# A change to a kernel

A Trainium2 kernel in raw Bass. Each change is traced through the code before it is run; then its result is given, and at the end why.

## The inputs

The reference program's inputs, by name, type and shape:

~~~text
x: float32 [1, 256, 256]
ctx_1024: float32 [1, 4096, 256]
mask_Bx1xS2_bk0: bool [1, 1, 4096]
mask_Bx1xSxS2_bf1: bool [1, 1, 256, 4096]
L0_xattn_W_out: float32 [256, 256]
L0_xattn_scale: float32 []
L0_xattn_log_C: float32 []
L0_attn_w_qkv: float32 [768, 256]
L0_attn_b_qkv: float32 [768]
L0_attn_qn_w: float32 [16]
L0_attn_kn_w: float32 [16]
L0_attn_w_proj: float32 [256, 256]
L0_attn_b_proj: float32 [256]
L0_ffn_weight: float32 [256, 256]
L1_xattn_Wq: float32 [256, 256]
L1_xattn_bq: float32 [256]
L1_xattn_Wk: float32 [256, 256]
L1_xattn_bk: float32 [256]
L1_xattn_Wv: float32 [256, 256]
L1_xattn_bv: float32 [256]
L1_xattn_Wo: float32 [256, 256]
L1_xattn_bo: float32 [256]
L1_attn_Wq: float32 [16, 64, 256]
L1_attn_bq: float32 [16, 64]
L1_attn_Wk: float32 [16, 64, 256]
L1_attn_bk: float32 [16, 64]
L1_attn_Wv: float32 [16, 64, 256]
L1_attn_bv: float32 [16, 64]
L1_attn_proj: float32 [1024, 256]
L1_ffn_g1: float32 [256]
L1_ffn_g2: float32 [256]
L1_ffn_Wq: float32 [256, 256]
L1_ffn_Wkc: float32 [64, 256]
L1_ffn_Wvc: float32 [64, 256]
L1_ffn_Wo: float32 [256, 256]
L1_ffn_Wr: float32 [8, 256]
L1_ffn_expert_bias: float32 [8]
L1_ffn_sW1: float32 [256, 256]
L1_ffn_sW2: float32 [256, 256]
L1_ffn_sW3: float32 [256, 256]
L1_ffn_eW1: float32 [8, 256, 256]
L1_ffn_eW2: float32 [8, 256, 256]
L1_ffn_eW3: float32 [8, 256, 256]
~~~

## The kernel

This version passes the check below. Parts that the changes do not touch are left out, as marked.

~~~python
from contextlib import ExitStack
import numpy as np
import concourse.bass as bass
from concourse import mybir
F32 = mybir.dt.float32
BF16 = mybir.dt.bfloat16
I32 = mybir.dt.int32
U8 = mybir.dt.uint8
ALU = mybir.AluOpType
ACT = mybir.ActivationFunctionType
AX = mybir.AxisListType
P = 128
S = 256
D = 256
S2 = 4096
H = 16
DH = D // H
# ... lines 18 to 48 left out
    def sem(self, name):
        if name not in self.sems:
            self.sems[name] = self.ctx.enter_context(self.nc.semaphore(name))
        return self.sems[name]
class Order:
    def __init__(self, eng, sem, count):
        self.eng, self.sem, self.count = eng, sem, count
# ... lines 56 to 60 left out
def allocate(k):
    nc = k.nc
    k.kd0 = nc.dram_tensor("k_parts_l0", [H, PARTS * DH, S2], BF16, kind="Internal").ap()
    k.kd1 = nc.dram_tensor("k_parts_l1", [H, PARTS * DH, S2], BF16, kind="Internal").ap()
    k.qd = nc.dram_tensor("q_parts", [2, PARTS, D, S], BF16, kind="Internal").ap()
    k.ps = k.ctx.enter_context(nc.psum_tensor("ps", [P, 8, 512], F32))
# ... lines 67 to 83 left out
    k.q_all = k.sb("q_all", [P, H, S], BF16)
# ... lines 85 to 122 left out
    k.w_proj0 = carve(H // 4 * D).rearrange("p (t n) -> p t n", t=H // 4)
# ... lines 124 to 143 left out
    k.head_mask = k.sb("head_mask", [P, P // DH])
    k.ones_sq = k.sb("ones_sq", [P, P])
    k.w_qkn = k.sb("w_qkn", [P, 2, DH])
    k.nmax = k.sb("nmax", [P, 2 * H])
    k.sums = k.sb("sums", [P, 2 * H])
    k.inv = k.sb("inv", [P, 2 * H])
# ... lines 150 to 159 left out
    k.q_mask = pf[:, 0:H * S].rearrange("p (h q) -> p h q", q=S)
    k.qk = pf[:, 4096:5120].rearrange("p (t n) -> p t n", t=QT)
    k.qk_sq = pf[:, 5120:6144].rearrange("p (t n) -> p t n", t=QT)
    k.kT_self = pf[:, 6144:6656].rearrange("p (t n) -> p t n", t=KT)
    k.v_self = pf[:, 6656:7680].rearrange("p (t h n) -> p t h n", t=KT, h=H)
# ... lines 165 to 189 left out
def layer_norm(k, dve, link, src, dst, done):
# ... lines 191 to 195 left out
    for t in range(QT):
        v.tensor_scalar(dst[:, t, :], src[:, t, :], k.ln_mv[:, t, 0:1], k.rs_y[:, t:t + 1],
                        ALU.subtract, ALU.mult).then_inc(done, 1)
def rsqrt(k, link, n):
    v, y, t = k.rs_v[:, 0:n], k.rs_y[:, 0:n], k.rs_t[:, 0:n]
    vec = k.nc.vector
    link(vec.tensor_scalar(y.bitcast(I32), v.bitcast(I32), -0.5, RSQRT_MAGIC, ALU.mult, ALU.add))
    for _ in range(3):
        link(vec.tensor_tensor(t, y, y, ALU.mult))
        link(vec.scalar_tensor_tensor(out=t, in0=t, scalar=-0.5, in1=v, op0=ALU.mult, op1=ALU.mult))
        link(vec.scalar_tensor_tensor(out=y, in0=t, scalar=1.5, in1=y, op0=ALU.add, op1=ALU.mult))
# ... lines 207 to 232 left out
def load_k_unit(k, sp, kd, h, half, slot, loaded):
    ks = slice(half * UNIT_KEYS, (half + 1) * UNIT_KEYS)
# ... lines 235 to 244 left out
def load_ctx_rows(k, eng, half):
    cols = slice(half * D // 2, (half + 1) * D // 2)
    eng.dma_start(k.v_rows[:, :, cols], k.i["ctx_1024"].rearrange("a (c p) d -> p (a c) d", p=P)[:, :, cols]
                  ).then_inc(k.sem(f"ctx_in{half}"), 16)
# ... lines 249 to 264 left out
def stage_prepare(k):
# ... lines 266 to 270 left out
    with nc.Block() as block:
# ... lines 272 to 298 left out
        def _(act):
# ... lines 300 to 312 left out
            a.activation(k.neg_cap[:, :], k.cap[:, :], ACT.Copy, scale=-1.0).then_inc(k.sem("cap"), 1)
            for n in range(n_blk + 1):
                if n < n_blk:
                    act.wait_ge(k.sem(f"ctxT_in{n}"), 16)
                    a.activation(parts[:, n, 0, :], blk[:, n], ACT.Copy).then_inc(k.sem("k0_hi"), 1)
                if n >= 1:
                    act.wait_ge(k.sem("k0_res"), n)
                    a.activation(parts[:, n - 1, 1, :], res[:, (n - 1) % 2], ACT.Copy).then_inc(k.sem("k0_mid"), 1)
        @block.vector
        def _(dve):
# ... lines 323 to 329 left out
            link(v.tensor_reduce(k.head_mask[:, :], k.ident[:, :].rearrange("p (j d) -> p j d", d=DH), AX.X, ALU.add))
            dve.wait_ge(k.sem("small_in"), 48)
            link(v.tensor_scalar(k.keep[:, :], k.keep_u8[:, :], -1.0, 1.0, ALU.mult, ALU.add))
# ... lines 333 to 336 left out
            link(v.tensor_scalar(k.q_f[:, :, :].rearrange("p c q -> p (c q)"), k.ps[:, 0, :], k.l0_scale[:, 0:1],
                                 1.0 / np.sqrt(DH), ALU.mult, ALU.mult))
# ... lines 339 to 355 left out
def stage_cross0(k):
# ... lines 357 to 368 left out
    with nc.Block() as block:
        @block.sync
        def _(sp):
# ... lines 372 to 403 left out
            with sp.Fori(1, H // 2 - 1) as it:
                body(it, True)
            body(H // 2 - 1, False)
            for j in range(2):
                sp.wait_ge(kd_out[j], 16 * PARTS * (H // 2))
            sp.wait_ge(k.sem("w2_in"), 16 * 15)
        @block.gpsimd
        def _(pool):
            g = nc.gpsimd
            def stage(h, b, fresh):
                if not fresh:
                    pool.wait_ge(s["pv"], 2 * h - 2)
                g.tensor_tensor(k.v_st[:, b, :, 0:DH], k.v_rows[:, :, bass.ds(h * DH, DH)],
                                k.keep[:, :].unsqueeze(2).to_broadcast([P, NCH, DH]), ALU.mult).then_inc(s["staged"], 1)
# ... lines 418 to 422 left out
            with pool.Fori(1, H // 2) as it:
# ... lines 424 to 426 left out
        def _(act):
            a = nc.scalar
            def body(it, first):
                for j in range(4):
# ... lines 431 to 437 left out
                    a.activation(probs[:, j % 2], probs[:, j % 2], ACT.Exp, bias=k.neg_cap[:, 0:1], scale=k.cap[:, 0:1]
                                 ).then_inc(s["exp"], 1)
            body(0, True)
            with act.Fori(1, H // 2) as it:
                body(it, False)
        @block.tensor
        def _(pe):
# ... lines 445 to 477 left out
            def project(it, j, first):
# ... lines 479 to 484 left out
                bank = 6 + j % 2
                if j < 2:
                    o = k.ps[:, bank, :]
# ... lines 488 to 490 left out
                else:
                    for m in range(2):
                        ch = 2 * (j - 2) + m
                        o = k.ps[:, bank, m * D:(m + 1) * D]
# ... lines 495 to 513 left out
            with pe.Fori(1, H // 2) as it:
                body(it, False)
            for c in range(4):
                pv(H // 2 - 1, 3, c, False)
            sel(H - 1, 1)
        @block.vector
        def _(dve):
# ... lines 521 to 552 left out
            def normalise(h, b):
# ... lines 554 to 557 left out
                v.tensor_tensor(k.o_nat[:, :, bass.ds(h * DH, DH)], o[:, :, 0:DH],
                                k.rec[:, b, :].unsqueeze(2).to_broadcast([P, QT, DH]), ALU.mult).then_inc(s["o_read"], 1)
# ... lines 560 to 576 left out
            with dve.Fori(1, H // 2) as it:
                body(it, False)
            copy_acc(H - 1, 1)
            normalise(H - 1, 1)
def rows_linear(k, src, n_k, w, bias, bank, done):
    t = k.nc.tensor
    for q in range(QT):
        o = k.ps[:, bank, q * D:(q + 1) * D]
# ... lines 585 to 658 left out
    scores(1)
    for n in range(n_pairs):
        if n + 2 < n_pairs:
            scores(n + 2)
        turn(n)
        if n >= 1:
            values(n - 1)
    values(n_pairs - 1)
def small_act(k, act, a):
    sc = k.nc.scalar
    s = {n: k.sem("small_" + n) for n in ("max", "exp", "PT", "PT_copied", "out")}
    def copy_turned(n):
        q = a.pairs[n][1]
        nk = a.tiles(q) * P
        act.wait_ge(s["PT"], a.base + n + 1)
        if n >= 2:
            act.wait_ge(s["out"], a.base + n - 1)
        sc.activation(k.sp_T[:, n % 2, :].rearrange("p (e m) -> p e m", e=2)[:, :, 0:nk],
                      k.ps[:, 2 + n % 2, :].rearrange("p (e m) -> p e m", e=2)[:, :, 0:nk], ACT.Copy).then_inc(s["PT_copied"], 1)
    for n, (h0, q) in enumerate(a.pairs):
        nk = a.tiles(q) * P
        act.wait_ge(s["max"], a.base + n + 1)
        if n >= 2:
            act.wait_ge(s["PT"], a.base + n - 1)
        for e in range(2):
            sc.activation(k.sp_rows[:, n % 2, e, 0:nk], k.ps[:, n % 2, e * S:e * S + nk], ACT.Exp,
                          bias=k.nmax[:, 2 * n + e:2 * n + e + 1],
                          accum_out=k.sums[:, 2 * n + e:2 * n + e + 1]).then_inc(s["exp"], 1)
        if n >= 1:
            copy_turned(n - 1)
    copy_turned(len(a.pairs) - 1)
def small_dve(k, dve, a):
    v = k.nc.vector
    s = {n: k.sem("small_" + n) for n in ("S", "max", "exp", "pn", "inv")}
    def row_max(n):
        q = a.pairs[n][1]
        nk = a.tiles(q) * P
        dve.wait_ge(s["S"], a.base + n + 1)
        v.tensor_reduce(k.nmax[:, 2 * n:2 * n + 2], k.ps[:, n % 2, :].rearrange("p (e m) -> p e m", e=2)[:, :, 0:nk],
                        AX.X, ALU.max, negate=True).then_inc(s["max"], 1)
    row_max(0)
    row_max(1)
    for n, (h0, q) in enumerate(a.pairs):
        nk = a.tiles(q) * P
        dve.wait_ge(s["exp"], 2 * (a.base + n + 1))
        v.reciprocal(k.inv[:, 2 * n:2 * n + 2], k.sums[:, 2 * n:2 * n + 2]).then_inc(s["inv"], 1)
        dve.wait_ge(s["inv"], a.base + n + 1)
        for e in range(2):
            v.tensor_scalar(k.sp_rows[:, n % 2, e, 0:nk], k.sp_rows[:, n % 2, e, 0:nk],
                            k.inv[:, 2 * n + e:2 * n + e + 1], None, ALU.mult).then_inc(s["pn"], 1)
        if n + 2 < len(a.pairs):
            row_max(n + 2)
def stage_self0(k):
    nc = k.nc
    vec, sc, t = nc.vector, nc.scalar, nc.tensor
    att = Small(k, H, False,
                q_of=lambda h, q: k.q_mask[:, h, q * P:(q + 1) * P],
                k_of=lambda h, nk: k.kT_self[:, h // 8, 0:nk],
                v_of=lambda h, c: k.v_self[:, c, h, :],
                out_of=lambda h, q, r: k.ps[32 * (h % 4):32 * (h % 4) + 32, 4 + h // 8, (h // 4 % 2) * S + q * P:(h // 4 % 2) * S + (q + 1) * P])
    with nc.Block() as block:
        @block.sync
        def _(sp):
            sp.dma_start(k.mask_u8, k.i["mask_Bx1xSxS2_bf1"].rearrange("a b (t p) n -> p (a b t) n", p=P)).then_inc(k.sem("d_mask_in"), 16)
        @block.gpsimd
        def _(pool):
            nc.gpsimd.memset(k.v_self[:, :, :, :], 0.0).then_inc(k.sem("b_v_z"), 1)
        @block.tensor
        def _(pe):
            update_pe(k, pe, "a", k.oT, KT, k.w_out0, True)
            pe.wait_ge(k.sem("a_xnT"), 1)
            for q in range(QT):
                for c in range(KT):
                    last = t.matmul(k.ps[:, 3 + q, :], k.xnT[:, c, q * P:(q + 1) * P], k.w_qkv0[:, c, 0:2 * D],
                                    start=(c == 0), stop=(c == KT - 1))
            last.then_inc(k.sem("b_qk"), 1)
            rows_linear(k, k.xnT, KT, k.w_qkv0[:, :, 2 * D:3 * D], None, 5, k.sem("b_v"))
            pe.wait_ge(k.sem("c_w_sum"), 1)
            t.matmul(k.ps[:, 7, 0:1], k.ones_sq[:, :], k.w_sum[:, :], start=True, stop=True).then_inc(k.sem("c_w_total"), 1)
            pe.wait_ge(k.sem("b_qkn"), QT)
# ... lines 739 to 745 stand in the diff
            pe.wait_ge(k.sem("b_qm_dve"), H // 2)
            pe.wait_ge(k.sem("b_qm_act"), H // 2)
            pe.wait_ge(k.sem("b_v_in"), QT)
            small_pe(k, pe, att)
            update_pe(k, pe, "b", k.oT_pad, 4, k.w_proj0, False, norm=False)
            pe.wait_ge(k.sem("c_aq"), 1)
            o = k.ps[:, 2, :].bitcast(BF16)
            for q in range(QT):
                for c in range(KT):
                    last = t.transpose(o[:, c * S + q * P:c * S + (q + 1) * P], k.a_q[:, q, c * P:(c + 1) * P], k.ident_bf[:, :])
            last.then_inc(k.sem("c_aqT_ps"), 1)
            pe.wait_ge(k.sem("c_aqT"), 1)
            rows_linear(k, k.a_qT, KT, k.w_tern, None, 3, k.sem("c_y"))
            pe.wait_ge(k.sem("c_xn"), QT)
            transpose_rows(k, k.xn, 2, k.sem("c_xnT_ps"))
        @block.scalar
        def _(act):
            act.wait_ge(k.sem("d_mask_in"), 16)
            for q in range(QT):
                sc.activation(k.mask_bias[:, q, :], k.mask_u8[:, q, :], ACT.Copy, scale=-MASKED, bias=MASKED,
                                     accum_out=k.mask_sum[:, q:q + 1]).then_inc(k.sem("d_bias"), 1)
            act.wait_ge(k.sem("b_qk_rows"), 1)
# ... lines 768 to 774 stand in the diff
            link = Order(dve, k.sem("dve_order"), k.dve_ordered).link
            update_dve(k, dve, link, "a", None, True)
            vec.tensor_reduce(k.w_sum[:, :], k.w_ffn0[:, :, :].rearrange("p t n -> p (t n)"), AX.X, ALU.add,
                              apply_absolute_value=True).then_inc(k.sem("c_w_sum"), 1)
            dve.wait_ge(k.sem("b_qk"), 1)
            vec.tensor_tensor(k.qk[:, :, :], k.ps[:, 3:5, :], k.b_qkv0[:, 0:2 * D].unsqueeze(1).to_broadcast([P, QT, 2 * D]), ALU.add).then_inc(k.sem("b_qk_rows"), 1)
            dve.wait_ge(k.sem("b_v"), 1)
            dve.wait_ge(k.sem("b_v_z"), 1)
            b_v = k.b_qkv0[:, 2 * D:3 * D].rearrange("p (h d) -> p h d", d=DH)
            for q in range(QT):
                vec.tensor_tensor(k.v_self[:, q, :, 0:DH], k.ps[:, 5, q * D:(q + 1) * D].rearrange("p (h d) -> p h d", d=DH), b_v,
                                  ALU.add).then_inc(k.sem("b_v_in"), 1)
            dve.wait_ge(k.sem("b_sq"), 1)
            link(vec.tensor_reduce(k.rs_v[:, :], k.qk_sq[:, :, :].rearrange("p t (h d) -> p (t h) d", d=DH), AX.X, ALU.add))
            link(vec.tensor_scalar(k.rs_v[:, :], k.rs_v[:, :], 1.0 / DH, 1e-6, ALU.mult, ALU.add))
            rsqrt(k, link, 64)
            link(vec.tensor_scalar(k.w_qkn[:, 0, :], k.w_qkn[:, 0, :], 1.0 / np.sqrt(DH), None, ALU.mult))
            heads = k.qk[:, :, :].rearrange("p t (h d) -> p (t h) d", d=DH)
            link(vec.tensor_tensor(heads, heads, k.rs_y[:, :].unsqueeze(2).to_broadcast([P, 4 * H, DH]), ALU.mult))
# ... lines 794 to 810 stand in the diff
            update_dve(k, dve, link, "b", k.b_proj0, False, norm=False)
            layer_norm(k, dve, link, k.x, k.xn, k.sem("c_xn0"))
            dve.wait_ge(k.sem("c_xn0"), QT)
            link(vec.tensor_reduce(k.a_scale[:, :], k.xn[:, :, :], AX.X, ALU.max, apply_absolute_value=True))
            link(vec.tensor_scalar(k.a_scale[:, :], k.a_scale[:, :], 1e-8, None, ALU.add))
            link(vec.reciprocal(k.a_inv[:, :], k.a_scale[:, :]))
            for q in range(QT):
                link(vec.tensor_scalar(k.xn[:, q, :], k.xn[:, q, :], k.a_inv[:, q:q + 1], 127.0, ALU.mult, ALU.mult))
            link(vec.tensor_scalar(k.xn[:, :, :], k.xn[:, :, :], 127.0, -128.0, ALU.min, ALU.max))
            vec.tensor_scalar(k.a_q[:, :, :], k.xn[:, :, :], ROUND, -ROUND, ALU.add, ALU.add).then_inc(k.sem("c_aq"), 1)
            dve.wait_ge(k.sem("c_aqT_ps"), 1)
            vec.tensor_copy(k.a_qT[:, :, :].rearrange("p c q -> p (c q)"), k.ps[:, 2, :].bitcast(BF16)[:, 0:KT * S]).then_inc(k.sem("c_aqT"), 1)
            link(vec.tensor_scalar(k.a_scale[:, :], k.a_scale[:, :], k.w_scale[:, 0:1], 1.0 / 127.0, ALU.mult, ALU.mult))
            dve.wait_ge(k.sem("c_y"), 1)
            for q in range(QT):
                link(vec.scalar_tensor_tensor(out=k.x[:, q, :], in0=k.ps[:, 3, q * D:(q + 1) * D], scalar=k.a_scale[:, q:q + 1],
                                              in1=k.x[:, q, :], op0=ALU.mult, op1=ALU.add))
            layer_norm(k, dve, link, k.x, k.xn, k.sem("c_xn"))
            dve.wait_ge(k.sem("c_xnT_ps"), 1)
            vec.tensor_copy(k.xnT[:, :, :].rearrange("p c q -> p (c q)"), k.ps[:, 2, :]).then_inc(k.sem("c_xnT"), 1)
def stage_cross1_prepare(k):
    nc = k.nc
    with nc.Block() as block:
        @block.sync
        def _(sp):
            for j in range(4):
                load_k_unit(k, sp, k.kd1, j // 2, j % 2, j, k.sem(f"d_k_in{j}"))
            store_q_parts(k, sp, 1)
            load_q_stack(k, sp, 1)
            sp.wait_ge(k.sem("q_loaded"), 16 * Q_LOADS * 2)
        @block.gpsimd
        def _(pool):
            g = nc.gpsimd
            link = Order(pool, k.sem("pool_order"), k.pool_ordered).link
            link(g.memset(k.q_all[MAXROW:LOROW, :, :], 0.0))
            link(g.memset(k.v_st[:, :, :, :], 0.0))
            link(g.memset(k.v_st[:, :, :, DH], 1.0))
        @block.vector
        def _(dve):
            v = nc.vector
            link = Order(dve, k.sem("dve_order"), k.dve_ordered).link
            dve.wait_ge(k.sem("d_bias"), QT)
            link(v.tensor_scalar(k.any_keep[:, :], k.mask_sum[:, :], MASKED * (S2 - 0.5), 1.0 / np.sqrt(DH), ALU.is_gt, ALU.mult))
            v.tensor_reduce(k.masked_f[:, :], k.mask_sum[:, :], AX.X, ALU.add).then_inc(k.sem("d_masked_sum"), 1)
            dve.wait_ge(k.sem("d_total"), 1)
            v.tensor_scalar(k.masked_i[:, :], k.ps[0:1, 6, 0:1], 0.0, None, ALU.is_lt).then_inc(k.sem("d_masked"), 1)
            dve.wait_ge(k.sem("d_q"), 1)
            for q in range(QT):
                v.tensor_scalar(k.xn[:, q, :], k.ps[:, 3, q * D:(q + 1) * D], k.any_keep[:, q:q + 1], None, ALU.mult).then_inc(k.sem("d_q_rows"), 1)
            dve.wait_ge(k.sem("d_qT"), 1)
            link(v.tensor_copy(k.q_f[:, :, :].rearrange("p c q -> p (c q)"), k.ps[:, 4, :]))
            split_q(k, link).then_inc(k.sem("q_split"), 1)
        @block.tensor
        def _(pe):
            rows_linear(k, k.xnT, KT, k.w1_q, k.b1_qo[0:1, 0, :], 3, k.sem("d_q"))
            pe.wait_ge(k.sem("d_masked_sum"), 1)
            nc.tensor.matmul(k.ps[0:1, 6, 0:1], k.ones_sq[:, 0:1], k.masked_f[:, :], start=True, stop=True).then_inc(k.sem("d_total"), 1)
            pe.wait_ge(k.sem("d_q_rows"), QT)
            transpose_rows(k, k.xn, 4, k.sem("d_qT"))
def stage_cross1(k):
    nc = k.nc
    groups = 2 * GROUPS
    m_blocks = S2 // 512
    n_m = QT * m_blocks
    M_EARLY = 2
    m_beside = [2, 2, 2, 2, 2, 2, 2, 0]
    assert M_EARLY + sum(m_beside) == n_m
    MT0 = S + 32 * QT
    PV_LAG = 2
    probs = k.probs[:, :, :, :].rearrange("p b (g c) q -> p (b g) c q", c=GROUP_CH)
    s = {n: k.sem("d_" + n) for n in (
        "scores", "exp", "pv", "q_staged", "v_staged", "m_scores", "m_read", "m_ops", "m_parts",
        "m_turned", "m_rows", "acc_copied", "sel", "rec", "o_read")}
    k_in = [k.sem(f"d_k_in{j}") for j in range(4)]
    qm_in = [k.sem(f"d_qm_in{b}") for b in range(2)]
    def scores_bank(g):
        return k.ps[:, 2 * (g % 2):2 * (g % 2) + 2, :].rearrange("p b (c q) -> p (b c) q", q=S)
    def pairs_of_heads(eng, body):
        body(0, True, False)
        with eng.Fori(1, H // 2 - 1) as it:
            body(it, False, False)
        body(H // 2 - 1, False, True)
    with nc.Block() as block:
        @block.sync
        def _(sp):
# ... lines 896 to 900 left out
            with sp.Fori(1, H // 2) as it:
# ... lines 902 to 908 left out
        def _(pool):
# ... lines 910 to 919 left out
            with pool.Fori(1, H // 2) as it:
# ... lines 921 to 923 left out
        def _(act):
# ... lines 925 to 936 left out
            def m_rows(h, b):
                act.wait_ge(s["m_turned"], h + 1)
                act.wait_ge(s["q_staged"], h + 1)
                nc.scalar.activation(k.q_st[MAXROW:LOROW, b, :].rearrange("p (t n) -> p t n", t=QT),
                                     k.ps[MAXROW:LOROW, 4:4 + QT, MT0:MT0 + P], ACT.Copy).then_inc(s["m_rows"], 1)
            def copy_acc(h, b):
                act.wait_ge(s["pv"], groups * h + groups)
                nc.scalar.activation(k.acc_sb[:, b, :], k.ps[:, 4 + b, 0:S], ACT.Copy).then_inc(s["acc_copied"], 1)
            m_rows(0, 0)
            pairs_of_heads(act, body)
            copy_acc(H - 1, 1)
        @block.tensor
        def _(pe):
            t = nc.tensor
            def m_scores(it, b, idx, masked, first):
                h = 2 * it + b
                blk, q = divmod(idx, QT)
                half = blk // (m_blocks // 2)
                if idx == 0:
                    pe.wait_ge(qm_in[b], 16 * (it + 1))
                if idx % (n_m // 2) == 0:
                    pe.wait_ge(k_in[2 * b + half], 16 * K_LOADS * (it + 1))
# ... lines 959 to 962 left out
                last = t.matmul(o, k.q_m[0:MAXROW, b, q * P:(q + 1) * P], k.k_st[0:MAXROW, 2 * b + half, key0:key0 + 512],
# ... lines 964 to 1010 left out
            def all_heads(masked):
# ... lines 1012 to 1039 left out
                sel(H - 1, 1)
# ... lines 1041 to 1046 left out
        def _(dve):
# ... lines 1048 to 1064 left out
            def normalise(h, b):
# ... lines 1066 to 1069 left out
                v.tensor_tensor(k.o_nat[:, :, bass.ds(h * DH, DH)], o[:, :, 0:DH],
                                k.rec[:, b, :].unsqueeze(2).to_broadcast([P, QT, DH]), ALU.mult).then_inc(s["o_read"], 1)
# ... lines 1072 to 1087 left out
            normalise(H - 1, 1)
def load_late_weights(k, sp):
# ... lines 1090 to 1100 left out
    for half in range(2):
        sp.dma_start(k.f_wkc[:, :, half * E_DH:(half + 1) * E_DH],
# ... lines 1103 to 1108 left out
def rms_norm(k, dve, link, src, done):
# ... lines 1110 to 1112 left out
    link(v.tensor_tensor(k.rs_t[:, 0:QT], k.ln_mv[:, :, 0], k.ln_mv[:, :, 0], ALU.mult))
# ... lines 1114 to 1116 left out
    for t in range(QT):
        v.tensor_scalar(k.xn[:, t, :], src[:, t, :], k.rs_y[:, t:t + 1], None, ALU.mult).then_inc(done, 1)
def weigh_turned(k, dve, which, ready, done):
    dve.wait_ge(ready, 1)
    for c in range(KT):
        k.nc.vector.tensor_scalar(k.xnT[:, c, :], k.ps[:, 2, c * S:(c + 1) * S], k.f_g[:, which, c:c + 1], None,
                                  ALU.mult).then_inc(done, 1)
def stage_self1(k):
    nc, i = k.nc, k.i
    v, sc, t = nc.vector, nc.scalar, nc.tensor
# ... lines 1127 to 1147 left out
    with nc.Block() as block:
# ... lines 1149 to 1173 left out
        def _(pe):
# ... lines 1175 to 1177 left out
            for n, (w, m) in enumerate(jobs):
                if n >= 4:
                    wait_evacuated(pe, n)
                if w < 2:
                    for half in range(2):
                        tile = 2 * m + half
                        for c in range(KT):
                            last = t.matmul(k.ps[:, 4 + n % 4, half * S:(half + 1) * S], k.e_w[:, w, c, tile * P:(tile + 1) * P],
# ... lines 1186 to 1252 left out
        def _(act):
            for n in by_act:
                w, m = jobs[n]
                act.wait_ge(k.sem("e_job"), n + 1)
                for half in range(2):
                    tile = 2 * m + half
                    for e in range(2):
                        rows = slice(e * E_DH, (e + 1) * E_DH)
                        ins = sc.activation(k.e_kM[rows, 2 * tile + e, :], k.ps[rows, 4 + n % 4, half * S:(half + 1) * S],
# ... lines 1262 to 1265 left out
            for e in range(2):
                rows = slice(e * E_DH, (e + 1) * E_DH)
                sc.activation(k.e_kM[rows, e, :], k.ps[rows, 5, 0:S], ACT.Copy).then_inc(k.sem("f_qkv"), 1)
            sc.activation(k.f_v, k.ps[:, 6, 0:2 * E_DH].rearrange("p (t n) -> p t n", t=KT), ACT.Copy).then_inc(k.sem("f_qkv"), 1)
            small_act(k, act, latent)
            def gate(n):
# ... lines 1272 to 1274 left out
                sc.activation(k.f_tanh[:, n % 2, :], k.ps[:, n % 2, :], ACT.Tanh, scale=0.5).then_inc(k.sem("g_tanh"), 1)
            act.wait_ge(k.sem("g_lg"), 1)
            sc.activation(k.f_rw[:, :, :], k.f_lg[:, :, :], ACT.Exp).then_inc(k.sem("g_rexp"), 1)
            gate(0)
            act.wait_ge(k.sem("g_diff"), 1)
            sc.activation(k.f_w[:, 1, :], k.f_w[:, 0, :], ACT.Exp).then_inc(k.sem("g_wexp"), 1)
# ... lines 1281 to 1283 left out
        def _(dve):
# ... lines 1285 to 1287 left out
            for n in by_dve:
                w, m = jobs[n]
                dve.wait_ge(k.sem("e_job"), n + 1)
                if w == 0:
                    for half in range(2):
                        ins = v.tensor_scalar(k.e_qT[:, 2 * m + half, :], k.ps[:, 4 + n % 4, half * S:(half + 1) * S],
                                              k.e_bqk[:, 0, 2 * m + half:2 * m + half + 1], 1.0 / np.sqrt(E_DH), ALU.add, ALU.mult)
# ... lines 1295 to 1303 left out
            link(v.scalar_tensor_tensor(out=xf, in0=k.ps[:, 1, :], scalar=1.0 / np.sqrt(E_DH), in1=xf, op0=ALU.mult, op1=ALU.add))
# ... lines 1305 to 1310 left out
            v.tensor_scalar(k.f_qT.rearrange("p t q -> p (t q)"), k.ps[:, 3, :], 1.0 / np.sqrt(E_DH), None, ALU.mult).then_inc(k.sem("f_qkv"), 1)
# ... lines 1312 to 1328 left out
            link(v.tensor_tensor(k.f_rw[:, :, :], k.f_rw[:, :, :], of_row(k.f_w[:, 3, :]), ALU.mult))
# ... lines 1330 to 1335 left out
            link(v.tensor_tensor(k.f_eq[:, :, :, :], k.f_eq[:, :, :, :], k.f_low[:, :, :].unsqueeze(1).to_broadcast([P, QT, N_EXP, N_EXP]), ALU.mult))
            link(v.tensor_tensor(k.f_gt[:, :, :, :], k.f_gt[:, :, :, :], k.f_eq[:, :, :, :], ALU.add))
            link(v.tensor_reduce(k.f_rank[:, :, :], k.f_gt[:, :, :, :], AX.X, ALU.add))
            for n in range(2):
                link(v.tensor_scalar(k.f_sel[:, n], k.f_rank[:, :, :], float(n), None, ALU.is_equal))
                link(v.tensor_tensor(k.f_pick[:, n], k.f_sel[:, n], k.f_rw[:, :, :], ALU.mult))
            link(v.tensor_reduce(k.f_p[:, :, :], k.f_pick[:, :, :, :], AX.X, ALU.add))
            v.tensor_tensor(k.f_w[:, 0, :], k.f_p[:, 1, :], k.f_p[:, 0, :], ALU.subtract).then_inc(k.sem("g_diff"), 1)
            def hidden(n):
# ... lines 1345 to 1348 left out
                link(v.scalar_tensor_tensor(out=k.f_gate[:, b, :], in0=k.f_tanh[:, b, :], scalar=1.0, in1=k.ps[:, b, :],
                                            op0=ALU.add, op1=ALU.mult))
                v.scalar_tensor_tensor(out=k.f_hT[:, b].rearrange("p t q -> p (t q)"), in0=k.f_gate[:, b, :], scalar=0.5,
                                       in1=k.ps[:, 2 + b, :], op0=ALU.mult, op1=ALU.mult).then_inc(k.sem("g_h"), 1)
# ... lines 1353 to 1356 left out
            link(v.tensor_tensor(k.f_w[:, 3, :], k.f_w[:, 1, :], k.f_w[:, 2, :], ALU.mult))
            for n in range(2):
                link(v.tensor_tensor(k.f_sel[:, n], k.f_sel[:, n], of_row(k.f_w[:, 2 + n, :]), ALU.mult))
            link(v.tensor_tensor(k.f_comb[:, :, 0:N_EXP], k.f_sel[:, 0], k.f_sel[:, 1], ALU.add))
            for n in range(N_EXP + 1):
# ... lines 1362 to 1366 left out
                for q in range(QT):
                    v.scalar_tensor_tensor(out=k.x[:, q, :], in0=k.ps[:, 4 + n % 2, q * D:(q + 1) * D],
                                           scalar=k.f_comb[:, q, experts[n]:experts[n] + 1], in1=k.x[:, q, :],
                                           op0=ALU.mult, op1=ALU.add).then_inc(k.sem("f_x"), 1)
# ... lines 1371 to 1419 left out
~~~

## The check

Each version is built for the chip and then run in the instruction-level simulator with its race detector on. The run must end, and the outputs must be finite and agree with the reference within bounds. A version can fail by a data race, a semaphore race, a deadlock, NaN or inf, wrong values, a read of memory that it has not written, or a refusal by the build. The simulator fills memory that was never written with NaN and refuses most reads of bytes that still belong to an earlier tile.

## Change 1, to the kernel above

~~~diff
--- before.py
+++ after.py
@@ -739,7 +739,8 @@
             for q in range(QT):
                 for half in range(2):
                     for c in range(KT):
-                        last = t.transpose(k.ps[:, half, c * S + q * P:c * S + (q + 1) * P],
+                        bank, col = (2 * c, 0) if half == 0 else (1, c * S)
+                        last = t.transpose(k.ps[:, bank, col + q * P:col + (q + 1) * P],
                                            k.qk[:, q, half * D + c * P:half * D + (c + 1) * P], k.ident[:, :])
             last.then_inc(k.sem("b_qkT"), 1)
             pe.wait_ge(k.sem("b_kT"), 1)
@@ -768,7 +769,7 @@
             sc.activation(k.qk_sq[:, :, :], k.qk[:, :, :], ACT.Square).then_inc(k.sem("b_sq"), 1)
             act.wait_ge(k.sem("b_qkT"), 1)
             for h in range(8, H):
-                sc.activation(k.q_mask[:, h, :], k.ps[:, 0, S:2 * S], ACT.Copy, scale=k.head_mask[:, h - 8:h - 7]).then_inc(k.sem("b_qm_act"), 1)
+                sc.activation(k.q_mask[:, h, :], k.ps[:, 2, 0:S], ACT.Copy, scale=k.head_mask[:, h - 8:h - 7]).then_inc(k.sem("b_qm_act"), 1)
             small_act(k, act, att)
         @block.vector
         def _(dve):
@@ -794,17 +795,16 @@
             for q in range(QT):
                 row = k.qk[:, q, :].rearrange("p (s h d) -> p s h d", s=2, d=DH)
                 vec.tensor_tensor(row, row, k.w_qkn[:, :, :].unsqueeze(2).to_broadcast([P, 2, H, DH]), ALU.mult).then_inc(k.sem("b_qkn"), 1)
-            dve.wait_ge(k.sem("b_qkT"), 1)
-            vec.tensor_copy(k.kT_self[:, :, :].rearrange("p t n -> p (t n)"), k.ps[:, 1, :]).then_inc(k.sem("b_kT"), 1)
-            dve.wait_ge(k.sem("b_qm_act"), H // 2)
-            for h in range(8):
-                vec.tensor_scalar(k.q_mask[:, h, :], k.ps[:, 0, 0:S], k.head_mask[:, h:h + 1], None, ALU.mult).then_inc(k.sem("b_qm_dve"), 1)
             dve.wait_ge(k.sem("c_w_total"), 1)
             link(vec.tensor_scalar(k.w_scale[:, :], k.ps[:, 7, 0:1], 1.0 / (D * D), 1e-8, ALU.mult, ALU.add))
             link(vec.reciprocal(k.w_inv[:, :], k.w_scale[:, :]))
             link(vec.tensor_scalar(k.w_ffn0[:, :, :], k.w_ffn0[:, :, :], k.w_inv[:, 0:1], ROUND, ALU.mult, ALU.add))
             link(vec.tensor_scalar(k.w_ffn0[:, :, :], k.w_ffn0[:, :, :], -ROUND, 1.0, ALU.add, ALU.min))
             link(vec.tensor_scalar(k.w_tern[:, :, :], k.w_ffn0[:, :, :], -1.0, None, ALU.max))
+            dve.wait_ge(k.sem("b_qkT"), 1)
+            vec.tensor_copy(k.kT_self[:, :, :].rearrange("p t n -> p (t n)"), k.ps[:, 1, :]).then_inc(k.sem("b_kT"), 1)
+            for h in range(8):
+                vec.tensor_scalar(k.q_mask[:, h, :], k.ps[:, 0, 0:S], k.head_mask[:, h:h + 1], None, ALU.mult).then_inc(k.sem("b_qm_dve"), 1)
             small_dve(k, dve, att)
             dve.wait_ge(k.sem("small_out"), att.base + len(att.pairs))
             vec.tensor_copy(k.oT_pad[:, :, :].rearrange("p (b g) q -> p b (g q)", b=2), k.ps[:, 4:6, :]).then_inc(k.sem("b_oT"), 1)
~~~

### Trace

1. The diff, hunk by hunk.
 - PE transposes: q halves now go to `bank, col = (2 * c, 0)`, that is bank 0 for c=0 and bank 2 for c=1, both at column 0. k halves stay in bank 1 at `c * S`.
 - ACT: heads 8 to 15 read `k.ps[:, 2, 0:S]` instead of bank 0 columns S:2S.
 - DVE: the ternary weight block (`c_w_total`, `w_scale`, `w_inv`, `w_ffn0`, `w_tern`) moves ahead of `wait_ge(b_qkT, 1)`. The DVE wait `b_qm_act >= 8` is removed.

2. Transpose destinations by hand, with P=128 and S=256.
 - q=0: half 0 c=0 gives bank 0 columns 0:128; c=1 gives bank 2 columns 0:128; half 1 gives bank 1 columns 0:128 and 256:384.
 - q=1: bank 0 128:256, bank 2 128:256, bank 1 128:256 and 384:512.
 - Bank 0 0:256 is read by DVE, bank 2 0:256 by ACT, and bank 1 0:512 by the `kT_self` copy. Every column read has been written. The sources in `k.qk` are unchanged, so head h≥8 still gets c=1 of q, with mask column h-8. Values agree.

3. Does one increment cover three banks? `last` is q=1, half 1, c=1, in bank 1. The Trainium skill's TensorE page states that MATMULs start and complete in program order, and a transpose is a MATMUL in transpose mode. So `b_qkT` = 1 covers the earlier writes to banks 0 and 2.

4. Is bank 2 free when PE writes it? Within this block, the earlier possible user is the "a" update, whose body is left out. PE passes `pe.wait_ge(k.sem("a_xnT"), 1)` before the qkv matmuls read `k.xnT`, so whatever bank fed `xnT` has been read by then. The only printed copy of this form, for `c_xnT`, increments on the very copy that reads bank 2. Later PE writes go to banks 3, 4, 5 and 7. On the printed lines, no reader of bank 2 remains outstanding at the transposes.

5. Who uses bank 2 after ACT? `small_act` reads `k.ps[:, 2 + n % 2, :]`, so the small attention puts its turned rows in banks 2 and 3, and its scores in 0 and 1. PE enters `small_pe` only after `b_kT >= 1`, `b_qm_dve >= 8` and `b_qm_act >= 8`. ACT gives 8 increments (h = 8..15) and DVE gives 8 (h = 0..7). All reads of banks 0, 1 and 2 are therefore done before any overwrite. These PE waits survive the diff.

6. Is the removed DVE wait on `b_qm_act` still needed? It kept DVE and ACT out of bank 0 together. By the PSUM page, two engines reading one bank and quadrant at once collide even at disjoint columns. Now DVE reads bank 1, then bank 0; ACT reads bank 2 only. Could ACT start on bank 2 while PE still writes there? `act.wait_ge(k.sem("b_qkT"), 1)` comes first. In SBUF the writes are `q_mask[:, 0:8]` and `q_mask[:, 8:16]`, with elements 0:2048 and 2048:4096 of `pf`, and both only read `head_mask`. No overlap results.
 Anything that leaned transitively on the wait? The next DVE work, `row_max(0)`, waits on `S`, which PE gives after its own `b_qm_act` wait.

7. Can the moved block deadlock? DVE now needs `c_w_total` before `b_qkT`. PE issues the bank 7 matmul after `c_w_sum`, and before `pe.wait_ge(k.sem("b_qkn"), QT)`. DVE increments `c_w_sum` early, and also `b_v`'s consumers and both `b_qkn` increments come before the moved block. PE then transposes irrespective of `w_tern`. ACT waits only on `b_qkT`. No cycle.

8. Data of the moved block. `w_scale` reads bank 7 while PE may be transposing into 0, 1 and 2: different banks. `w_ffn0` is rewritten after `c_w_total`, which follows the completed `w_sum` reduction. Each moved instruction remains in `link`, with its own chain order unchanged. `w_tern` is read by PE after `c_aqT`, far later.
 One new overlap: `w_tern` and `w_ffn0` may now be written while PE reads `qk` or ACT writes `q_mask`. `qk` is `pf` 4096:5120 and `q_mask` 0:4096; where `w_tern` and `w_ffn0` live is left out, so nothing printed shows an alias.

9. Operands: the ACT read of fp32 PSUM with a `[P,1]` scale is the same form, with only the bank changed. All outputs stay within one bank.

10. Weighing: the riskiest new access is ACT's read of bank 2 against PE's turned rows. `pe.wait_ge(k.sem("b_qm_act"), H // 2)` closes it. The remaining doubt is an unseen alias of `w_tern`. The forecast is a pass.

Verdict before the run: it passes the check (chance of passing: 88 in 100).

### Result

The version passed the check.

## Why change 1 passed

A near version failed with a data race:

~~~text
PsumBankConflict: PSUM bank conflict (core 0): Activation READ(ps) and the earlier DVE READ(ps) both use PSUM bank 0, partitions 0-31, and nothing orders them: the earlier instruction is DVE instruction #230 and engine Activation is only synchronized with DVE instructions through #220.
[cut]
~~~

From that version to this one:

~~~diff
--- before.py
+++ after.py
@@ -740,5 +740,6 @@
                 for half in range(2):
                     for c in range(KT):
-                        last = t.transpose(k.ps[:, half, c * S + q * P:c * S + (q + 1) * P],
+                        bank, col = (2 * c, 0) if half == 0 else (1, c * S)
+                        last = t.transpose(k.ps[:, bank, col + q * P:col + (q + 1) * P],
                                            k.qk[:, q, half * D + c * P:half * D + (c + 1) * P], k.ident[:, :])
             last.then_inc(k.sem("b_qkT"), 1)
@@ -769,5 +770,5 @@
             act.wait_ge(k.sem("b_qkT"), 1)
             for h in range(8, H):
-                sc.activation(k.q_mask[:, h, :], k.ps[:, 0, S:2 * S], ACT.Copy, scale=k.head_mask[:, h - 8:h - 7]).then_inc(k.sem("b_qm_act"), 1)
+                sc.activation(k.q_mask[:, h, :], k.ps[:, 2, 0:S], ACT.Copy, scale=k.head_mask[:, h - 8:h - 7]).then_inc(k.sem("b_qm_act"), 1)
             small_act(k, act, att)
         @block.vector
~~~

The easiest place to break is the pair of evacuations after `b_qkT`: DVE builds heads 0 to 7 and ACT heads 8 to 15. Before the change both read bank 0, and `dve.wait_ge(k.sem("b_qm_act"), H // 2)` held DVE until ACT's eight reads were done. That wait is gone. The deciding rule comes from the PSUM page and the message alike: two engines' accesses to one bank and quadrant need an order, even two reads; the page adds that disjoint columns do not help.

What replaces the wait is placement. `bank, col = (2 * c, 0) if half == 0 else (1, c * S)` puts the second half of q in bank 2, and ACT reads `k.ps[:, 2, 0:S]`. DVE reads banks 1 and 0.

The near version differs only in those lines: there ACT read `k.ps[:, 0, S:2 * S]`. Its message names an Activation read and a DVE read of bank 0, with ACT synchronized only through #220 and the DVE read at #230. The message does not name the lines, but the only reads that the diff takes off bank 0 are ACT's `q_mask` reads, and the only printed DVE reads of bank 0 left unordered with them are DVE's own `q_mask` reads, since `row_max` waits on `S`, which comes after PE's `b_qm_act` wait.

Reuse is closed too: PE waits for `b_kT`, `b_qm_dve` and `b_qm_act` (eight each for the last two) before `small_pe`.

On a chip. No chip run of this version is shown, and a pass in the simulator leaves that open.

The trace in hindsight. The forecast was right. Step 6 decided it: it asked what the removed wait protected and closed it with separate banks. Step 4's "The only printed copy of this form" is false: the `c_aqT` copy also reads bank 2 and increments on itself. Step 7's "ACT waits only on `b_qkT`" is false: ACT waits earlier on `d_mask_in` and `b_qk_rows`; the latter is incremented by DVE before the moved block, so no cycle follows. Step 4 rests partly on the left-out update body, and step 8 on the left-out placement of `w_tern` and `w_ffn0`; the pass settles both doubts for the simulator. Step 10 ranks the turned rows as riskiest, while the near version broke at the reads of step 6.

To carry over. When a change removes a wait between ScalarE and VectorE reads of PSUM, check by bank and quadrant, not by column, that the two no longer meet, and that the producer's writes moved along with the reader.
